# A change to a kernel

A Trainium2 kernel in raw Bass. Each change is traced through the code before it is run; then its result is given, and at the end why.

## The inputs

The reference program's inputs, by name, type and shape:

~~~text
x: float32 [4, 512, 128]
ctx_1024: float32 [4, 77, 128]
L0_xattn_Wq: float32 [128, 128]
L0_xattn_bq: float32 [128]
L0_xattn_Wk: float32 [128, 128]
L0_xattn_bk: float32 [128]
L0_xattn_Wv: float32 [128, 128]
L0_xattn_bv: float32 [128]
L0_xattn_Wo: float32 [128, 128]
L0_xattn_bo: float32 [128]
L0_ffn_w_router: float32 [8, 128]
L0_ffn_Wg: float32 [8, 256, 128]
L0_ffn_Wu: float32 [8, 256, 128]
L0_ffn_Wd: float32 [8, 128, 256]
L0_ffn_sg: float32 [256, 128]
L0_ffn_su: float32 [256, 128]
L0_ffn_sd: float32 [128, 256]
L1_attn_W_qkv: float32 [384, 128]
L1_xattn_ln_media_w: float32 [128]
L1_xattn_ln_media_b: float32 [128]
L1_xattn_ln_lat_w: float32 [128]
L1_xattn_ln_lat_b: float32 [128]
L1_xattn_Wq: float32 [128, 1024]
L1_xattn_bq: float32 [1024]
L1_xattn_Wkv: float32 [128, 2048]
L1_xattn_bkv: float32 [2048]
L1_xattn_Wout: float32 [1024, 128]
L1_xattn_bout: float32 [128]
L1_ffn_cn_w1: float32 [128, 128]
L1_ffn_cn_b1: float32 [128]
L1_ffn_cn_w2: float32 [128, 64]
L1_ffn_cn_b2: float32 [64]
L1_ffn_cn_w3: float32 [64, 32]
L1_ffn_cn_b3: float32 [32]
L1_ffn_cn_w4: float32 [32, 1]
L1_ffn_cn_b4: float32 [1]
L1_ffn_gc_w1: float32 [128, 64]
L1_ffn_gc_b1: float32 [64]
L1_ffn_gc_w2: float32 [64, 32]
L1_ffn_gc_b2: float32 [32]
L1_ffn_gc_w3: float32 [32, 1]
L1_ffn_gc_b3: float32 [1]
L1_ffn_adaptive_range: float32 [1]
~~~

## The kernel

This version passes the check below. Parts that the changes do not touch are left out, as marked.

~~~python
from contextlib import ExitStack
import concourse.bass as bass
from concourse import mybir
F32 = mybir.dt.float32
F32R = mybir.dt.float32r
U32 = mybir.dt.uint32
ACT = mybir.ActivationFunctionType
ALU = mybir.AluOpType
AX = mybir.AxisListType
P = 128
B, S, D = 4, 512, 128
NT = S // P
TILES = B * NT
CK = 77
NH = 16
DH = D // NH
DW = 64
INNER = NH * DW
# ... lines 19 to 21 left out
KEYS_PAD = KEYS + 1
KB = (KEYS + P - 1) // P
# ... lines 24 to 34 left out
LN_SCALE = 65536.0
SCALE_N = DH ** -0.5
SCALE_W = DW ** -0.5
# ... lines 38 to 80 left out
    return [range(B)] if c < CYCLES - 1 else [range(2), range(2, B)]
def early_batch(e_all, after):
    b, rest = divmod(e_all - after - EXPERTS + 1, EXPERTS)
    return b if rest == 0 and 0 <= b < B - 1 else None
def lane_a_tasks():
    t = [("xT", "A", b) for b in range(B)] + [("rb", 0), ("ctxT",)] + [("rb", b) for b in range(1, B)]
    t += [("xT", "B", 0), ("qT0", 0)]
    for tt in range(TILES):
        t += [("pT", tt, g) for g in range(3)]
        for kind, b in between0(tt):
            t += {"cT": [("cT", b)], "x": [("xT", "B", b)], "q": [("qT0", b)], "media": [("mediaT",)], "xC": [("xT", "C", b)]}.get(kind, [])
# ... lines 92 to 98 stand in the diff
            for layer in range(4):
                for b in group:
                    if (c, layer, b) == LAST_INPUT:
                        t += [("xT", "F", B - 1)]
                    t += [("cn", c, layer, b)]
                if c == 0 and layer < 3:
                    t += [("gn", layer)]
    return {key: n for n, key in enumerate(t)}
def lane_v_tasks():
    t = [("k0",), ("v0",), ("cb0",)] + [("oA", b) for b in range(B)]
    for tt in range(TILES):
        if tt:
            t += [("pv0", tt - 1)]
        for kind, b in between0(tt):
# ... lines 113 to 118 left out
        if e_all == BIAS_ROW:
            t += [("cb1",)]
    t += [("kv", 0), ("kv", 1)] + [("oD", 0, h) for h in range(2)]
    for c in range(CYCLES):
        for b in range(B):
            if c == CYCLES - 1 and b == 2:
                t += [("back", 0), ("back", 1)]
            t += [("twist", c, b)]
    t += [("back", b) for b in range(B - 2, B)]
    return {key: n for n, key in enumerate(t)}
LA, LV = lane_a_tasks(), lane_v_tasks()
# ... lines 130 to 135 stand in the diff
def step_tasks(p):
    t = {}
    if p + 2 < PAIRS:
        t[0], t[3], t[5] = [("Q", p + 2)], [("K", p + 2)], [("Kt", p + 2)]
    if p + 1 < PAIRS:
        t[6] = [("c", p + 1)]
    b, hp = divmod(p, NHP)
    if b + 1 < B and hp >= NHP - KB:
        j = hp - (NHP - KB)
        t[2] = [("V", b + 1, 2 * j)]
        t[7] = [("V", b + 1, 2 * j + 1)]
    if b == 0 and hp < NHP - KB:
        for slot, j in ((2, 2 * hp), (7, 2 * hp + 1)):
            if j < KB:
                t[slot] = [("V", 0, 2 * j + 1)]
    if p:
        t[8] = [("oT", p - 1)]
# ... lines 153 to 158 stand in the diff
        t.setdefault(9, []).append(("latT", LAT_STEPS[p]))
    return t
def splits(tasks, slot):
# ... lines 162 to 173 stand in the diff
    return {key: n for n, key in enumerate(t + EPILOGUE)}
PJ = proj_tasks()
def decoder(nc, x, ctx, wq0, bq0, wk0, bk0, wv0, bv0, wo0, bo0, w_router, w_g, w_u, w_d, s_g, s_u, s_d, w_qkv,
            med_w, med_b, lat_w, lat_b, wq1, bq1, wkv1, bkv1, wout1, bout1,
            cw1, cb1_, cw2, cb2_, cw3, cb3_, cw4, cb4_, gw1, gb1, gw2, gb2, gw3, gb3, arange, out):
    es = ExitStack()
    with es:
        def sb(name, shape, dt=F32):
            return es.enter_context(nc.sbuf_tensor(name, shape, dt))
        def sem(name):
            return es.enter_context(nc.semaphore(name))
        X_EVEN = sb("X_EVEN", [P, TILES, D])
# ... lines 186 to 189 left out
        XT = sb("XT", [P, B, S])
        Y = sb("Y", [P, B, NT, D])
        big_at = nc.sbuf_base
        BIG = sb("BIG", [P, 6656])
# ... lines 194 to 203 left out
        ident = sb("ident", [P, P])
        ones = sb("ones", [P, P])
        half_neg = sb("half_neg", [P, NT])
        lnb = sb("lnb", [P, 1])
# ... lines 208 to 253 left out
        QA = [[sb(f"QA{r}{h}", [P, S], F32R) for h in range(2)] for r in range(3)]
        KA = [[sb(f"KA{r}{h}", [P, KEYS_PAD], F32R) for h in range(2)] for r in range(3)]
        QB = [[sb(f"QB{r}{h}", [P, S], F32R) for h in range(2)] for r in range(3)]
# ... lines 257 to 263 left out
        VXA = sb("VXA", [P, 2, KB, NH, DW + 1])
        NW = HB * EXPERTS * D
        vflat = VXA[:].rearrange("p a j h d -> p (a j h d)")
# ... lines 267 to 293 left out
        QD = X_EVEN[:].rearrange("p (b t) n -> p b t n", b=B)
# ... lines 295 to 297 left out
        NSQ = 2 * NT * NH
        sums_at = 3 * NW + B * NT * (D + 1) + 2 * NT * D
        SSQ = [vflat[:, sums_at + NSQ * b:sums_at + NSQ * b + NSQ] for b in range(B - 1)] + [BIG[:, 6520:6520 + NSQ]]
        QTD = XT
# ... lines 302 to 312 left out
        PS = es.enter_context(nc.psum_tensor("PS", [P, 8, 512], F32))
        def bank_a(n):
            return PS[:, 4 + n % 2, :]
        def bank_v(n):
            return PS[:, 6 + n % 2, :]
# ... lines 318 to 320 left out
        a_full, a_free, v_full, v_free = (sem(n) for n in ("a_full", "a_free", "v_full", "v_free"))
        var_ready, rstd_ready, x_ready = sem("var_ready"), sem("rstd_ready"), sem("x_ready")
        dve_seq, act_seq = sem("dve_seq"), sem("act_seq")
# ... lines 324 to 332 left out
        vx_ones, sqq_ready, ssq_ready, lnorm_ready, pow_ready, qkn_ready, spe_ready, sp_ready, kvb_ready = (
            sem(n) for n in ("vx_ones", "sqq_ready", "ssq_ready", "lnorm_ready", "pow_ready", "qkn_ready", "spe_ready", "sp_ready", "kvb_ready"))
        pj_full, pj_free, hi_ready = (sem(n) for n in ("pj_full", "pj_free", "hi_ready"))
# ... lines 336 to 351 left out
        def _(sp):
# ... lines 353 to 393 left out
            for p in range(PAIRS):
                r = p % 3
                sp.wait_ge(pj_free, PJ["c", p] + 1)
                for h in range(2):
                    row = DW * (1 - h)
# ... lines 399 to 405 left out
        def _(pool):
            pool.memset(ident[:], 0.0).then_inc(consts, 1)
# ... lines 408 to 410 left out
            pool.memset(lnb[:], 0.5 * 11.090354888959125).then_inc(consts, 1)
# ... lines 412 to 419 left out
            pool.affine_select(out=ident[:], in_=ident[:], compare_op=ALU.not_equal, fill=1.0, base=0,
# ... lines 421 to 431 left out
            def settled(ins):
                setup[0] += 1
                ins.then_inc(setup_done, 1)
                pool.wait_ge(setup_done, setup[0])
            def last_layers():
                pool.wait_ge(cn_in, N_CN)
                settled(pool.tensor_copy(cn4[0:32, :], w4col[:, 0:1].broadcast_to([32, P])))
                settled(pool.tensor_copy(gn3[:], w4col[:, 1:2].broadcast_to([32, P])))
# ... lines 440 to 448 left out
            settled(pool.tensor_copy(bv0b[:], b0s[:, 2:3].broadcast_to([P, P])))
            for r in range(3):
                for h in range(2):
                    lo = DW * (1 - h)
                    settled(pool.memset(QB[r][h][lo:lo + DW, :].bitcast(F32), 0.0))
                    settled(pool.memset(KBt[r][h][lo:lo + DW, :].bitcast(F32), 0.0))
            for r in range(3):
                for h in range(2):
                    lo = DW * (1 - h)
                    settled(pool.memset(KBt[r][h][lo:lo + 1, :].bitcast(F32), 1.0))
# ... lines 459 to 462 left out
            def residual0(b):
                pool.wait_ge(a_full, LA["xT", "B", b] + 1)
# ... lines 465 to 494 left out
            def invert(b):
                pool.wait_ge(ssq_ready, b + 1)
                pool.tensor_tensor(SSQ[b], SSQ[b], half_neg[:, 0:1].broadcast_to([P, NSQ]), ALU.pow).then_inc(pow_ready, 1)
            pool.memset(VXv[:, :, :, D:D + 1], 1.0).then_inc(vx_ones, 1)
            for b in range(B):
                rstd(("C", b))
                if b < 2:
                    split_x(b + 2)
                if b < B - 1:
                    invert(b)
                if b == 0:
                    for n in range(3):
                        split_wide(n)
            split_wide(3)
            split_wide(4)
            rstd(("D", 0))
            rstd(("lat", 0))
            split_lat(0)
            split_wide(5)
# ... lines 514 to 519 stand in the diff
            for b in range(B):
                if b:
                    rstd(("D", b))
                    rstd(("lat", b))
                    split_lat(b)
                pool.wait_ge(x_ready, LN["lat", b] + 1)
                pool.tensor_tensor(xtile("D", b), xtile("D", b), CB1[:].unsqueeze(1).broadcast_to([P, NT, D]), ALU.add).then_inc(xr_ready, 1)
            last_layers()
            for p in range(STEPS):
                if p % NHP == 1 and p > 1:
                    rstd(("E", p // NHP - 1))
            rstd(("E", B - 1))
            for b in range(B):
                rstd(("F", b))
        @block.scalar
        def _(act):
            def evac(key, dst, rows=P, cols=512, func=ACT.Copy, shape=None, **kw):
                n = LA[key]
                act.wait_ge(a_full, n + 1)
                src = bank_a(n)[0:rows, 0:cols]
                if shape:
                    src = src.rearrange(shape[0], **shape[1])
                act.activation(dst, src, func, **kw).then_inc(a_free, 1)
# ... lines 543 to 549 left out
            for b in range(B):
                evac(("xT", "A", b), XT[:, b, :])
            for b in range(B):
                evac(("rb", b), RBv[:, b, :])
                if b == 0:
                    evac(("ctxT",), ctxT[:].rearrange("p b k -> p (b k)"), cols=B * CK)
                for j in range(NT):
                    act.wait_ge(sim_ready, NT * b + j + 1)
                    act.activation(EX[:, b % 2, j, :], EX[:, b % 2, j, :], ACT.Exp,
                                   accum_out=rsum[:, NT * b + j:NT * b + j + 1]).then_inc(exp_ready, 1)
            def input0(b):
                evac(("xT", "B", b), XT[:, b, :])
            def queries0(b):
                evac(("qT0", b), QT0[:, b, :], func=ACT.Identity, bias=b0s[:, 0:1])
            def exp0(tt):
                act.wait_ge(s0_sub, tt + 1)
                act.activation(SM[:, tt % 2, :], SM[:, tt % 2, :], ACT.Exp, scale=SCALE_N).then_inc(p0_ready, 1)
            def exp_top(b):
                act.wait_ge(dl_ready, b + 1)
                act.activation(etop[:, b, :], dl[:, b, :], ACT.Exp).then_inc(etop_ready, 1)
            input0(0)
            def split_x(b):
                act.wait_ge(a_free, LA["xT", "C", b] + 1)
# ... lines 573 to 582 left out
            for tt in range(TILES):
                if tt >= 2:
                    act.wait_ge(v_full, LV["pv0", tt - 2] + 1)
                for g in range(2):
                    evac(("pT", tt, g), PT0[:, tt % 2, 4 * g:4 * g + 4, :].rearrange("p c n -> p (c n)"))
                n = LA["pT", tt, 2]
                act.wait_ge(a_full, n + 1)
                act.activation(PT0[:, tt % 2, 8, :], bank_a(n)[:, 0:P], ACT.Copy)
                act.activation(PT0[0:chunk_rows(9), tt % 2, 9, :], bank_a(n)[0:chunk_rows(9), P:2 * P], ACT.Copy).then_inc(a_free, 1)
# ... lines 592 to 595 left out
                for kind, b in between0(tt):
                    if kind == "cT":
                        evac(("cT", b), C0T[:, b, :])
                    elif kind == "x":
                        input0(b)
                    elif kind == "q":
                        queries0(b)
                    elif kind == "media":
                        act.wait_ge(perc_in, N_PERC)
                        evac(("mediaT",), MEDT[:, :, 0:CK], cols=B * CK, shape=("p (b k) -> p b k", {"k": CK}),
                             func=ACT.Identity, scale=lnw[:, 0:1], bias=lnw[:, 1:2])
                        act.wait_ge(a_free, LA["mediaT",] + 1)
                        act.activation(MEDT[:, :, CK:CK + 1], MEDT[:, :, CK - 1:CK], ACT.Copy).then_inc(med_ready, 1)
                    elif kind == "xC":
                        evac(("xT", "C", b), XT[:, b, :])
# ... lines 611 to 614 left out
            evac(("xT", "C", B - 2), XT[:, B - 2, :])
            evac(("cT", B - 1), C0T[:, B - 1, :])
            def qkv(b):
                for t in range(NT):
                    n = LA["qkv", b, t]
                    act.wait_ge(a_full, n + 1)
                    act.activation(QD[:, b, t, :], bank_a(n)[:, 0:D], ACT.Copy)
                    act.activation(KD[:, b, t, :], bank_a(n)[:, D:2 * D], ACT.Copy)
                    act.activation(VXv[:, b, t, 0:D], bank_a(n)[:, 2 * D:3 * D], ACT.Copy).then_inc(a_free, 1)
                act.wait_ge(a_free, LA["qkv", b, NT - 1] + 1)
                if b:
                    act.wait_ge(ssq_ready, b)
                act.activation(SQ[:, 0], QD[:, b], ACT.Square).then_inc(sqq_ready, 1)
# ... lines 628 to 630 left out
            for n in range(B * EXPERTS * HB):
# ... lines 632 to 634 left out
                act.activation(SG[:, n % 4, :], PS[:, n % 2, :], ACT.Silu).then_inc(silu_ready, 1)
# ... lines 636 to 638 left out
                if n % HB == 1 and early_batch(e_all, D_INPUT) is not None:
                    b = early_batch(e_all, D_INPUT)
                    evac(("xT", "D", b), XT[:, b, :])
                if n % HB == 1 and early_batch(e_all, D_QKV) is not None:
                    qkv(early_batch(e_all, D_QKV))
# ... lines 644 to 652 left out
                if n == HB * (LAST_ROUTER + 2) - 1:
                    evac(("xT", "C", B - 1), XT[:, B - 1, :])
                    exp_top(B - 1)
            def soft_exp(b):
                act.wait_ge(qkn_ready, b + 1)
                act.activation(QD[:, b], QD[:, b], ACT.Exp).then_inc(spe_ready, 1)
                act.activation(KD[:, b], KD[:, b], ACT.Exp).then_inc(spe_ready, 1)
            def soft_ln(b):
                act.wait_ge(spe_ready, 2 * b + 2)
                act.activation(QD[:, b], QD[:, b], ACT.Ln, bias=ones[:, 0:1])
                act.activation(KD[:, b], KD[:, b], ACT.Ln, bias=ones[:, 0:1]).then_inc(sp_ready, 1)
            def latents(b):
                evac(("latT", b), LATT[:, b, :], func=ACT.Identity, scale=lnw[:, 2:3], bias=lnw[:, 3:4])
                act.wait_ge(a_free, LA["latT", b] + 1)
                act.activation(LATHI[:, b, :], LATT[:, b, :], ACT.Copy).then_inc(lathi_ready, 1)
            for b in range(2):
                soft_exp(b)
            for b in range(2):
                soft_ln(b)
            last = B - 1
            evac(("qT", 0), QTD[:, 0, :])
            evac(("qT", 1), QTD[:, 1, :])
            act.wait_ge(v_full, LV["down", B - 1, E] + 1)
            act.wait_ge(wkv_in, 16)
            split_wide(3)
# ... lines 678 to 687 stand in the diff
            def hi(key, h):
                kind, p = key
                r, hp = p % 3, p % NHP
                n = PJ[key]
                own, other = slice(DW * h, DW * h + DW), slice(DW * (1 - h), DW * (1 - h) + DW)
                act.wait_ge(pj_full, n + 1)
                if p >= 3 and kind == "Q" and h == 0:
                    act.wait_ge(sw_ready, SLOTS * (p - 2))
                if kind == "Q":
                    dsts, width, bias = (QA[r][h][own, :], QB[r][h][own, :]), S, b1s[own, 0, hp:hp + 1]
                elif kind == "K":
                    dsts, width, bias = (KA[r][h][own, 0:S], KA[r][h][other, 0:S]), S, b1s[own, 1, hp:hp + 1]
                else:
                    dsts, width, bias = (KA[r][h][own, S:KEYS_PAD], KA[r][h][other, S:KEYS_PAD]), KEYS_PAD - S, b1s[own, 1, hp:hp + 1]
                for dst in dsts:
                    act.activation(dst, PS[own, 6 + n % 2, 0:width], ACT.Identity, bias=bias).then_inc(hi_ready, 1)
            def lat_lead(b):
                act.wait_ge(pj_free, PJ["latT", b] + 1)
                act.activation(LATHI[:, b, :], LATT[:, b, :], ACT.Copy).then_inc(lathi_ready, 1)
            for key in PROLOGUE:
# ... lines 708 to 720 stand in the diff
                    g = SLOTS * p + slot
                    j = slot % KB
                    rows = min(P, KEYS - P * j)
                    act.wait_ge(sw_ready, g + 1)
                    if g >= 4:
                        act.wait_ge(pv_ready, g - 3)
# ... lines 727 to 732 stand in the diff
            for b in range(B - 1):
                evac(("xT", "F", b), FS[:, b, :])
            act.wait_ge(cn_in, N_CN)
            global_layers = ((gact1[:], 64, ACT.Gelu, 1.0 / S, gnb[0:64, 0:1]), (gact2[:], 32, ACT.Gelu, 1.0, gnb[0:32, 1:2]),
                             (gth[:], P, ACT.Tanh, 0.5, cbias[:, 1:2]))
            layers = ((H1, ACT.Gelu, 1.0, cnb[:, 0:1]), (H2, ACT.Gelu, 1.0, cnb[:, 1:2]),
                      (H3, ACT.Gelu, 1.0, cnb[:, 2:3]), (TH, ACT.Tanh, 0.5, cbias[:, 0:1]))
            for c, group, layer in [(c, group, layer) for c in range(CYCLES) for group in coupling_groups(c) for layer in range(4)]:
                dst, func, scale, bias = layers[layer]
                for b in group:
                    if (c, layer, b) == LAST_INPUT:
                        evac(("xT", "F", b), FS[:, b, :])
                    if layer == 3 and c:
                        act.wait_ge(state_ready, B * (c - 1) + b + 1)
                    evac(("cn", c, layer, b), dst[:, b, :], func=func, scale=scale, bias=bias)
                if c == 0 and layer < 3:
                    if layer == 2:
                        act.wait_ge(coef_ready, 1)
                    gdst, rows, func, scale, bias = global_layers[layer]
                    evac(("gn", layer), gdst, rows=rows, cols=B, func=func, scale=scale, bias=bias)
        @block.vector
        def _(dve):
# ... lines 755 to 783 left out
            for b in range(B):
                dve.wait_ge(rn_ready, b + 1)
                dve.tensor_tensor(DG[:, b, :].rearrange("p (t n) -> p t n", t=NT), ident[:].unsqueeze(1).broadcast_to([P, NT, P]),
                                  rn[:, NT * b:NT * b + NT].unsqueeze(2).broadcast_to([P, NT, P]), ALU.mult).then_inc(diag_ready, 1)
            def sims(b):
                for j in range(NT):
                    n = NT * b + j
                    dve.wait_ge(a_free, LA["rb", b] + 1)
# ... lines 792 to 796 left out
                    dve.tensor_tensor(EX[:, b % 2, j, :], PS[:, j, :], GX[:, n % 2, :], ALU.mult).then_inc(sim_ready, 1)
# ... lines 798 to 836 left out
            def max_sub(tt):
                r = tt % 2
                dve.wait_ge(s0_ready, tt + 1)
                scores = PS[:, 0:HG, 0:HPG * CK].rearrange("p a (h k) -> p a h k", k=CK)
                top0 = mx0[:, r, :].rearrange("p (a h) -> p a h", a=HG)
                link(dve.tensor_reduce(top0, scores, AX.X, ALU.max))
                if tt >= 2:
                    dve.wait_ge(a_full, LA["pT", tt - 2, 2] + 1)
# ... lines 845 to 888 left out
            for tt in range(TILES):
# ... lines 890 to 894 left out
                    norm_apply(("B", tt // NT - 1), Y[:, tt // NT - 1], xtile("B", tt // NT - 1))
                for kind, b in between0(tt):
                    if kind == "y":
                        y_b(b)
                    elif kind == "route":
# ... lines 900 to 902 left out
                        combine(b)
            divide0(TILES - 1)
            def gate(n):
                e_all, k = divmod(n, HB)
                dve.wait_ge(silu_ready, n + 1)
                dve.wait_ge(u_ready, n + 1)
                if e_all >= 3:
                    dve.wait_ge(v_full, LV["down", (e_all - 3) // EXPERTS, (e_all - 3) % EXPERTS] + 1)
                dve.tensor_tensor(HX[:, e_all % 3, k, :], PS[:, 2 + n % 2, :], SG[:, n % 4, :], ALU.mult).then_inc(h_ready, 1)
            def sum_squares(b):
                dve.wait_ge(sqq_ready, 2 * b + 2)
# ... lines 914 to 923 stand in the diff
                ins.then_inc(qkn_ready, 1)
            def accumulate(e_all):
                b, e = divmod(e_all, EXPERTS)
                n = LV["down", b, e]
                dve.wait_ge(v_full, n + 1)
                if e == E:
                    dve.tensor_tensor(Y[:, b], bank_v(n).rearrange("p (t d) -> p t d", t=NT), Y[:, b], ALU.add).then_inc(v_free, 1)
                else:
                    for t in range(NT):
                        ins = dve.scalar_tensor_tensor(Y[:, b, t, :], bank_v(n)[:, P * t:P * t + P], comb[:, b, t, e:e + 1],
                                                       XS["B"][:, NT * b + t, :] if e == 0 else Y[:, b, t, :], ALU.mult, ALU.add)
                    ins.then_inc(v_free, 1)
                dve.wait_ge(v_free, n + 1)
                if e == E:
                    if b == B - 1:
                        scale_qk(B - 2)
# ... lines 940 to 945 left out
            for e_all in range(B * EXPERTS):
# ... lines 947 to 950 left out
                if early_batch(e_all, D_SUMS) is not None:
                    sum_squares(early_batch(e_all, D_SUMS))
                if early_batch(e_all, D_NORMED) is not None and early_batch(e_all, D_NORMED) < B - 2:
                    scale_qk(early_batch(e_all, D_NORMED))
                if e_all == 0:
                    norm_apply(("B", B - 1), Y[:, B - 1], xtile("B", B - 1))
# ... lines 957 to 966 left out
            def gather_kv(b, kv, freed, n):
                dve.tensor_tensor(KVB[:, b, 0:D].rearrange("p (h d) -> p h d", h=NH), kv[:, 0:D].rearrange("p (h d) -> p h d", h=NH),
                                  hmask_s[:].unsqueeze(2).broadcast_to([P, NH, DH]), ALU.mult)
                dve.tensor_scalar_add(kse[:, b:b + 1], kv[:, D:D + 1], KSUM_EPS).then_inc(freed, 1)
# ... lines 971 to 984 left out
                    norm_apply(key, Y[:, b], xtile("D", b))
                else:
                    norm_apply(key, xtile("D", b), LAT[:, b])
            def latent_norm(i, b):
# ... lines 989 to 991 left out
                elif i == 1:
                    apply_d(("D", b))
                elif i == 2:
                    dve.wait_ge(x_ready, LN["D", b] + 1)
                    norm_stats(("lat", b), xtile("D", b))
                else:
                    apply_d(("lat", b))
            for b in range(2):
                n = LV["kv", b]
                dve.wait_ge(v_full, n + 1)
                gather_kv(b, bank_v(n), v_free, n)
            for h in range(2):
                n = LV["oD", 0, h]
                dve.wait_ge(v_full, n + 1)
# ... lines 1006 to 1015 stand in the diff
                r, hp = p % 3, p % NHP
                n = PJ[key]
                dve.wait_ge(hi_ready, 12 * p + {"Q": 0, "K": 4, "Kt": 8}[kind] + 2 * h + 2)
                rows, other = slice(DW * h, DW * h + DW), slice(DW * (1 - h), DW * (1 - h) + DW)
                if kind == "Q":
                    lead, dst, width, bias = QA[r][h][rows, :], QA[r][h][other, :], S, b1s[rows, 0, hp:hp + 1]
                elif kind == "K":
                    lead, dst, width, bias = KA[r][h][rows, 0:S], KBt[r][h][rows, 0:S], S, b1s[rows, 1, hp:hp + 1]
                else:
                    width = KEYS_PAD - S
                    lead, dst, bias = KA[r][h][rows, S:KEYS_PAD], KBt[r][h][rows, S:KEYS_PAD], b1s[rows, 1, hp:hp + 1]
                ins = dve.scalar_tensor_tensor(dst, PS[rows, 6 + n % 2, 0:width], bias, lead.bitcast(F32), ALU.add, ALU.subtract)
                if h == 1:
                    ins.then_inc(pj_free, 1)
            def value(key):
                _, b, u = key
                n = PJ[key]
# ... lines 1033 to 1036 left out
                dve.wait_ge(pj_full, n + 1)
                dve.tensor_copy(VXA[0:rows, b % 2, j, 8 * half:8 * half + 8, 0:DW],
                                PS[0:rows, 6 + n % 2, :].rearrange("p (h d) -> p h d", h=8)).then_inc(pj_free, 1)
            def c_rows(key):
                p = key[1]
                n = PJ[key]
                dve.wait_ge(pj_full, n + 1)
                if p >= 2:
                    dve.wait_ge(c_in[(p - 2) % 3], 32 * ((p - 2) // 3 + 1))
                dve.tensor_scalar_mul(crow[:, p % 2, :], PS[0:2 * NT, 6 + n % 2, 0:P], -1.0).then_inc(pj_free, 1)
            def task(key):
                kind = key[0]
                n = PJ[key]
                if kind == "V":
# ... lines 1051 to 1056 stand in the diff
                elif kind == "oD":
                    _, b, h = key
                    dve.wait_ge(pj_full, n + 1)
                    quotient_d(b, h, PS[:, 6 + n % 2, :]).then_inc(pj_free, 1)
                    dve.wait_ge(pj_free, n + 1)
                elif kind == "latT":
                    dve.wait_ge(pj_full, n + 1)
                    dve.tensor_scalar(LATT[:, key[1], :], PS[:, 6 + n % 2, :], lnw[:, 2:3], lnw[:, 3:4], ALU.mult, ALU.add).then_inc(pj_free, 1)
                elif kind == "oT":
                    dve.wait_ge(pj_full, n + 1)
                    dve.tensor_copy(OT[:, key[1] % NHP, :], PS[:, 6 + n % 2, :]).then_inc(pj_free, 1)
                else:
                    b = key[1]
                    dve.wait_ge(pj_full, n + 1)
                    dve.wait_ge(xr_ready, B + b + 1)
                    dve.tensor_tensor(Y[:, b], PS[:, 6 + n % 2, :].rearrange("p (t d) -> p t d", t=NT), xtile("D", b), ALU.add).then_inc(pj_free, 1)
            def maxima(p, u):
# ... lines 1074 to 1076 left out
                if m < NT:
                    dve.tensor_reduce(mxm[:, p % 2, h, m:m + 1], PS[:, 2 + g % 2, :], AX.X, ALU.max).then_inc(mu_free, 1)
                else:
                    dve.tensor_reduce(mxt[:, p % 2, h, :], PS[:, 2 + g % 2, 0:NT * (KEYS_PAD - S)].rearrange("p (t k) -> p t k", t=NT),
# ... lines 1081 to 1083 left out
            def head_out(head):
                p, h = divmod(head, 2)
                b = p // NHP
                o = PS[:, 4 + head % 2, 0:NT * (DW + 1)].rearrange("p (t d) -> p t d", t=NT)
                dve.wait_ge(pv_ready, KB * (head + 1))
                link(dve.reciprocal(rden[:, head % 2, :], o[:, :, DW]))
                if p >= 2:
                    dve.wait_ge(pj_full, PJ["oT", p - 2] + 1)
                dve.tensor_tensor(CT[:, p % 2, :, DW * h:DW * h + DW], o[:, :, 0:DW],
                                  rden[:, head % 2, :].unsqueeze(2).broadcast_to([P, NT, DW]), ALU.mult).then_inc(on_ready, 1)
            for key in PROLOGUE:
                if key[0] == "max":
                    maxima(0, key[1])
# ... lines 1097 to 1104 stand in the diff
                tasks = step_tasks(p)
                for slot in range(SLOTS):
                    if p + 1 < PAIRS:
                        for u in MAX_UNITS.get(slot, []):
                            maxima(p + 1, u)
                    if slot == 0 and p:
                        head_out(2 * p - 1)
                    if slot == KB:
# ... lines 1113 to 1118 stand in the diff
                        b = p // NHP - 1
                        if slot == 7:
                            dve.wait_ge(pj_free, PJ["yE", b] + 1)
                            norm_stats(("E", b), Y[:, b])
                        elif slot == 8:
                            norm_apply(("E", b), Y[:, b], xtile("E", b))
                    for key in tasks.get(slot, []):
                        if key[0] not in ("Q", "K", "Kt"):
                            task(key)
            head_out(2 * PAIRS - 1)
            task(EPILOGUE[0])
# ... lines 1130 to 1134 left out
            dve.wait_ge(pj_free, PJ["yE", B - 1] + 1)
            norm_stats(("E", B - 1), Y[:, B - 1])
            norm_apply(("E", B - 1), Y[:, B - 1], xtile("E", B - 1))
            for b in range(B):
                dve.wait_ge(a_free, LA["xT", "F", b] + 1)
                dve.tensor_reduce(gsum[:, b:b + 1], FS[:, b, :], AX.X, ALU.add).then_inc(gs_ready, 1)
            dve.wait_ge(a_free, LA["gn", 2] + 1)
# ... lines 1142 to 1151 left out
            for c in range(CYCLES):
                for b in range(B):
# ... lines 1154 to 1156 left out
                    dve.wait_ge(a_free, LA["cn", c, 3, b] + 1)
# ... lines 1158 to 1167 left out
        def _(pe):
            def lane_a(key, emit):
                n = LA[key]
                if n >= 2:
                    pe.wait_ge(a_free, n - 1)
# ... lines 1173 to 1184 left out
            def transposes(srcs, rows=P):
                def emit(bank):
                    for n, src in enumerate(srcs):
                        ins = pe.transpose(bank[0:src.shape[1], rows * n:rows * n + rows], src, ident[0:rows, 0:rows])
# ... lines 1189 to 1193 left out
            for b in range(B):
                pe.wait_ge(x_in[b], 16)
                lane_a(("xT", "A", b), transposes(tiles_of(xtile("0", b))))
            def dots(b):
                pe.wait_ge(diag_ready, b + 1)
                lane_a(("rb", b), lambda bank: mm(bank, ones[:], DG[:, b, :]))
                pe.wait_ge(a_free, LA["xT", "A", b] + 1)
                for j in range(NT):
                    if b:
                        pe.wait_ge(sim_ready, NT * (b - 1) + j + 1)
                    mm(PS[:, j, :], XT[:, b, P * j:P * j + P], XT[:, b, :]).then_inc(dots_ready, 1)
# ... lines 1205 to 1213 left out
            def context0():
                pe.wait_ge(ctx_in, 16)
                lane_a(("ctxT",), transposes([ctx_sb[:, b, :] for b in range(B)], rows=CK))
                pe.wait_ge(a_free, LA["ctxT",] + 1)
# ... lines 1218 to 1232 left out
            def input0(b):
                pe.wait_ge(x_ready, LN["A", b] + 1)
                lane_a(("xT", "B", b), transposes(tiles_of(xtile("A", b))))
            def queries0(b):
                pe.wait_ge(a_free, LA["xT", "B", b] + 1)
                lane_a(("qT0", b), lambda bank: mm(bank, wq0s[:], XT[:, b, :]))
            def input_c(b):
                pe.wait_ge(x_ready, LN["B", b] + 1)
                lane_a(("xT", "C", b), transposes(tiles_of(xtile("B", b))))
            def route(b):
                pe.wait_ge(a_free, LA["xT", "C", b] + 1)
# ... lines 1244 to 1249 left out
            def scores0(tt):
                b, t = divmod(tt, NT)
                pe.wait_ge(a_free, LA["qT0", b] + 1)
# ... lines 1253 to 1256 left out
                for g in range(HG):
                    rows = slice(P // HG * g, P // HG * (g + 1))
                    ins = mm(PS[:, g, 0:HPG * CK], QT0[rows, b, P * t:P * t + P], KBD[rows, b].rearrange("p h k -> p (h k)"))
# ... lines 1260 to 1264 left out
            def weigh0(tt):
                b = tt // NT
                pe.wait_ge(a_free, LA["pT", tt, 2] + 1)
# ... lines 1268 to 1279 left out
            def y_b(b):
                pe.wait_ge(a_free, LA["cT", b] + 1)
# ... lines 1282 to 1289 left out
            for tt in range(TILES):
# ... lines 1291 to 1295 left out
                for kind, b in between0(tt):
                    if kind == "cT":
                        c_t(b)
                    elif kind == "x":
                        input0(b)
                    elif kind == "q":
                        queries0(b)
                    elif kind == "y":
                        y_b(b)
                    elif kind == "media":
                        pe.wait_ge(x_ready, LN["media", 0] + 1)
                        lane_a(("mediaT",), transposes([ctxn[:, b, :] for b in range(B)], rows=CK))
                    elif kind == "xC":
                        input_c(b)
                    elif kind == "route":
# ... lines 1311 to 1315 left out
            def up(e_all):
# ... lines 1317 to 1322 left out
                for k in range(HB):
# ... lines 1324 to 1326 left out
                    product(PS[:, n % 2, :], UPHI[:, 0, HB * e + k, :], UPLO[:, 0, HB * e + k, :], *parts).then_inc(g_ready, 1)
                    if n >= 2:
                        pe.wait_ge(h_ready, n - 1)
                    product(PS[:, 2 + n % 2, :], UPHI[:, 1, HB * e + k, :], UPLO[:, 1, HB * e + k, :], *parts).then_inc(u_ready, 1)
# ... lines 1331 to 1348 left out
            def input_d(b):
                pe.wait_ge(x_ready, LN["C", b] + 1)
                lane_a(("xT", "D", b), transposes(tiles_of(xtile("C", b))))
            def qkv(b):
                pe.wait_ge(a_free, LA["xT", "D", b] + 1)
                pe.wait_ge(vx_ones, 1)
                for t in range(NT):
                    lane_a(("qkv", b, t), lambda bank: mm(bank[:, 0:3 * D], XT[:, b, P * t:P * t + P], wqkvT[:].rearrange("p k n -> p (k n)")))
# ... lines 1357 to 1360 left out
            for e_all in range(B * EXPERTS):
# ... lines 1362 to 1371 left out
                if early_batch(e_all, D_QKV) is not None:
                    qkv(early_batch(e_all, D_QKV))
            def turn_q(b):
                pe.wait_ge(sp_ready, b + 1)
                lane_a(("qT", b), transposes([QD[:, b, t, :] for t in range(NT)]))
# ... lines 1377 to 1380 left out
            def latents(b):
                pe.wait_ge(x_ready, LN["lat", b] + 1)
                lane_a(("latT", b), transposes(tiles_of(LAT[:, b])))
            def half_d(b, h, bank):
                for t in range(2):
                    tt = 2 * h + t
                    ins = mm(bank[:, (D + NH) * t:(D + NH) * (t + 1)], QTD[:, b, P * tt:P * tt + P], KVB[:, b, :])
                return ins
            for b in range(2):
                turn_q(b)
                lane_v(("kv", b), lambda bank: sum_kv(b, bank))
            pe.wait_ge(a_free, LA["qT", 0] + 1)
            pe.wait_ge(kvb_ready, 1)
            for h in range(2):
                lane_v(("oD", 0, h), lambda bank: half_d(0, h, bank))
            input_d(B - 1)
            qkv(B - 1)
            latents(0)
            pe.wait_ge(v_free, LV["oD", 0, 1] + 1)
            pe.wait_ge(silu_ready, B * EXPERTS * HB)
            pe.wait_ge(wide_lo, 5)
            def s_wide(p, slot):
                g = SLOTS * p + slot
                h, j = divmod(slot, KB)
# ... lines 1405 to 1411 stand in the diff
                    pe.wait_ge(pw_ready, g - 1)
                dst = PS[0:rows, g % 2, :]
                mm(dst, KA[r][h][:, P * j:P * j + rows], QA[r][h][:], stop=False)
                mm(dst, KBt[r][h][:, P * j:P * j + rows], QB[r][h][:], start=False).then_inc(sw_ready, 1)
            def pv(g):
                p, slot = divmod(g, SLOTS)
                h, j = divmod(slot, KB)
                b, hp = divmod(p, NHP)
                head = 2 * p + h
                rows = min(P, KEYS - P * j)
                pe.wait_ge(pw_ready, g + 1)
                if j == 0 and head >= 2:
                    pe.wait_ge(on_ready, head - 1)
                if j == 0 and hp == 0 and h == 0:
                    pe.wait_ge(pj_free, PJ["V", b, 2 * KB - (1 if b else 2)] + 1)
                if j == 0 and h == 0 and p == NHP // 2:
                    pe.wait_ge(pj_free, PJ["V", 0, 2 * KB - 1] + 1)
                for t in range(NT):
                    ins = mm(PS[:, 4 + head % 2, (DW + 1) * t:(DW + 1) * (t + 1)], PX[0:rows, g % 4, P * t:P * t + P],
                             VXA[0:rows, b % 2, j, 2 * hp + h, :], start=j == 0 and t == 0, stop=j == KB - 1, skip_group_check=True)
                ins.then_inc(pv_ready, 1)
            def max_unit(p, u):
                h, m = divmod(u, 5)
                g, r = 10 * p + u, p % 3
                if u == 0:
                    pe.wait_ge(hi_ready, 12 * (p + 1))
                    pe.wait_ge(pj_free, PJ["Kt", p] + 1)
                if g >= 2:
                    pe.wait_ge(mu_free, g - 1)
                if m < NT:
                    mm(PS[:, 2 + g % 2, :], QA[r][h][:, P * m:P * m + P], KA[r][h][:, 0:S]).then_inc(mu_full, 1)
                else:
                    w = KEYS_PAD - S
                    for t in range(NT):
                        ins = mm(PS[:, 2 + g % 2, w * t:w * t + w], QA[r][h][:, P * t:P * t + P], KA[r][h][:, S:KEYS_PAD])
                    ins.then_inc(mu_full, 1)
            def task(key):
                n = PJ[key]
                if n >= 2:
                    pe.wait_ge(pj_free, n - 1)
                bank = PS[:, 6 + n % 2, :]
                kind = key[0]
                if kind in ("Q", "K", "Kt"):
# ... lines 1455 to 1457 left out
                    if kind == "Q":
                        ins = product(bank, WQHI[:, cols], WQLO[:, cols], LATHI[:, b, :], LATLO[:, b, :])
                    elif kind == "K":
                        ins = product(bank, WKVHI[:, cols], WKVLO[:, cols], LATHI[:, b, :], LATLO[:, b, :])
                    else:
                        ins = product(bank[:, 0:KEYS_PAD - S], WKVHI[:, cols], WKVLO[:, cols], MEDHI[:, b, :], MEDLO[:, b, :])
                elif kind == "V":
                    _, b, u = key
                    pe.wait_ge(latlo_ready, b + 1)
                    pe.wait_ge(wide_lo, 7)
                    j, half = divmod(u, 2)
                    cols = slice(INNER + 512 * half, INNER + 512 * half + 512)
# ... lines 1470 to 1480 stand in the diff
                    b = key[1]
                    pe.wait_ge(x_ready, LN["lat", b] + 1)
                    for t in range(NT):
                        ins = pe.transpose(bank[:, P * t:P * t + P], LAT[:, b, t, :], ident[:])
                elif kind == "c":
                    p = key[1]
                    pe.wait_ge(cm_ready, 2 * (p + 1))
                    ins = pe.transpose(bank[0:2 * NT, 0:P], cmx[:, p % 2].rearrange("p h t -> p (h t)"), ident[:])
                elif kind == "oT":
                    p = key[1]
                    pe.wait_ge(on_ready, 2 * (p + 1))
                    for t in range(NT):
                        ins = pe.transpose(bank[:, P * t:P * t + P], CT[:, p % 2, t, :], ident[:])
                else:
                    b = key[1]
                    pe.wait_ge(pj_free, PJ["oT", NHP * b + NHP - 1] + 1)
                    for t in range(NT):
                        for c in range(NHP):
                            ins = mm(bank[:, P * t:P * t + P], OT[:, c, P * t:P * t + P], wout1s[:, c, :], start=c == 0, stop=c == NHP - 1)
                ins.then_inc(pj_full, 1)
# ... lines 1501 to 1510 stand in the diff
                tasks = step_tasks(p)
                for slot in range(SLOTS):
                    s_wide(p, slot)
                    if p + 1 < PAIRS:
                        for u in MAX_UNITS.get(slot, []):
                            max_unit(p + 1, u)
                    if SLOTS * p + slot:
                        pv(SLOTS * p + slot - 1)
                    for key in tasks.get(slot, []):
                        task(key)
            pv(SLOTS * STEPS - 1)
            task(EPILOGUE[0])
            def input_f(b):
                pe.wait_ge(x_ready, LN["E", b] + 1)
                lane_a(("xT", "F", b), transposes(tiles_of(xtile("E", b))))
# ... lines 1526 to 1536 left out
            for c, group, layer in [(c, group, layer) for c in range(CYCLES) for group in coupling_groups(c) for layer in range(4)]:
                w, src = layers[layer]
                if c == 0 and layer == 3:
                    pe.wait_ge(pj_free, len(PJ))
                for b in group:
                    if (c, layer, b) == LAST_INPUT:
                        input_f(b)
                        pe.wait_ge(a_free, LA["xT", "F", b] + 1)
                    elif c == 0 and layer == 0:
                        pe.wait_ge(a_free, LA["xT", "F", b] + 1)
                    if layer == 0 and c:
                        pe.wait_ge(state_ready, B * (c - 1) + b + 1)
                    if layer:
                        pe.wait_ge(a_free, LA["cn", c, layer - 1, b] + 1)
# ... lines 1551 to 1553 left out
                if c == 0 and layer < 3:
# ... lines 1555 to 1557 left out
                    else:
                        pe.wait_ge(a_free, LA["gn", layer - 1] + 1)
# ... lines 1560 to 1597 left out
~~~

## The check

Each version is built for the chip and then run in the instruction-level simulator with its race detector on. The run must end, and the outputs must be finite and agree with the reference within bounds. A version can fail by a data race, a semaphore race, a deadlock, NaN or inf, wrong values, a read of memory that it has not written, or a refusal by the build. The simulator fills memory that was never written with NaN and refuses most reads of bytes that still belong to an earlier tile.

## Change 1, to the kernel above

~~~diff
--- before.py
+++ after.py
@@ -92,7 +92,7 @@
     t += [("xT", "C", B - 2), ("cT", B - 1), ("xT", "C", B - 1)]
     for b in range(B - 1):
         t += [("xT", "D", b)] + [("qkv", b, i) for i in range(NT)]
-    t += [("qT", 0), ("qT", 1), ("xT", "D", B - 1)] + [("qkv", B - 1, i) for i in range(NT)] + [("latT", 0), ("qT", 2), ("qT", 3)]
+    t += [("qT", 0), ("qT", 1), ("xT", "D", B - 1)] + [("qkv", B - 1, i) for i in range(NT)] + [("latT", 0)]
     t += [("xT", "F", b) for b in range(B - 1)]
     for c in range(CYCLES):
         for group in coupling_groups(c):
@@ -130,6 +130,8 @@
 SLOTS = 2 * KB
 STEPS = PAIRS
 MAX_UNITS = {0: [0], 1: [1, 2], 2: [3, 4], 3: [5, 6], 4: [7], 5: [8, 9]}
+SOFT_EXP_STEP, SOFT_LN_STEP, SCALE_STEP = (0, 7), (1, 3), (0, 4)
+KV_STEPS = {(1, 8): 2, (2, 8): 3}
 OD_STEPS = {(0, 8): (1, 0), (0, 9): (1, 1), (2, 9): (2, 0), (3, 9): (2, 1), (5, 9): (3, 0), (6, 9): (3, 1)}
 LAT_STEPS = {1: 1, 4: 2, 7: 3}
 NORM_STEPS = {(p, slot): (i, b) for p, b in LAT_STEPS.items() for i, slot in enumerate((1, 3, 4, 6))}
@@ -153,6 +155,8 @@
     if b and hp == 0:
         t[9] = [("yE", b - 1)]
     for slot in range(8, SLOTS):
+        if (p, slot) in KV_STEPS:
+            t.setdefault(slot, []).extend([("qT", KV_STEPS[p, slot]), ("kv", KV_STEPS[p, slot])])
         if (p, slot) in OD_STEPS:
             t.setdefault(slot, []).append(("oD",) + OD_STEPS[p, slot])
     if p in LAT_STEPS:
@@ -162,12 +166,12 @@
     now = [(key, 0) for key in tasks.get(slot, []) if key[0] in ("Q", "K", "Kt")]
     return ([(key, 1) for key in tasks.get(slot - 1, []) if key[0] in ("Q", "K")] + now
             + [(key, 1) for key, _ in now if key[0] == "Kt"])
-PROLOGUE = ([("Q", 0), ("K", 0), ("Kt", 0), ("soft",), ("V", 0, 0), ("max", 0), ("max", 1), ("V", 0, 2), ("max", 2), ("max", 3),
-             ("V", 0, 4), ("max", 4), ("max", 5), ("V", 0, 6), ("max", 6), ("max", 7), ("V", 0, 8), ("max", 8), ("max", 9),
-             ("qT", 2), ("c", 0), ("kv", 2), ("Q", 1), ("qT", 3), ("K", 1), ("kv", 3), ("Kt", 1)])
+PROLOGUE = ([("Q", 0), ("K", 0), ("Kt", 0), ("V", 0, 0), ("max", 0), ("max", 1), ("Q", 1), ("V", 0, 2), ("max", 2), ("max", 3),
+             ("K", 1), ("V", 0, 4), ("max", 4), ("max", 5), ("Kt", 1), ("V", 0, 6), ("max", 6), ("max", 7), ("V", 0, 8),
+             ("max", 8), ("max", 9), ("c", 0)])
 EPILOGUE = [("oT", PAIRS - 1), ("yE", B - 1)]
 def proj_tasks():
-    t = [key for key in PROLOGUE if key[0] not in ("max", "soft", "qT")]
+    t = [key for key in PROLOGUE if key[0] != "max"]
     for p in range(STEPS):
         for slot in range(SLOTS):
             t += step_tasks(p).get(slot, [])
@@ -514,6 +518,7 @@
             split_wide(6)
             pool.wait_ge(v_full, LV["down", B - 1, E] + 1)
             settled(pool.memset(VXA[:, 0, :, :, DW:DW + 1], 1.0))
+            invert(B - 1)
             pool.wait_ge(pj_full, PJ["kv", B - 1] + 1)
             settled(pool.memset(VXA[:, 1, :, :, DW:DW + 1], 1.0))
             pool.wait_ge(v_free, LV["cb1",] + 1)
@@ -678,10 +683,6 @@
             split_wide(4)
             evac(("xT", "D", last), XT[:, last, :])
             qkv(last)
-            act.wait_ge(ssq_ready, B)
-            act.activation(SSQ[last], SSQ[last], ACT.Ln, scale=LN_SCALE).then_inc(act_seq, 1)
-            act.wait_ge(act_seq, 1)
-            act.activation(SSQ[last], SSQ[last], ACT.Exp, scale=-0.5, bias=lnb[:]).then_inc(lnorm_ready, 1)
             split_wide(5)
             split_wide(6)
             latents(0)
@@ -708,13 +709,6 @@
                 if key[0] in ("Q", "K", "Kt"):
                     for h in range(2):
                         hi(key, h)
-                elif key[0] == "soft":
-                    for b in range(2, B):
-                        soft_exp(b)
-                    for b in range(2, B):
-                        soft_ln(b)
-                elif key[0] == "qT":
-                    evac(key, QTD[:, key[1], :])
             for p in range(STEPS):
                 tasks = step_tasks(p)
                 for slot in range(SLOTS):
@@ -727,6 +721,12 @@
                     act.activation(PX[0:rows, g % 4, :], PS[0:rows, g % 2, :], ACT.Exp, scale=SCALE_W).then_inc(pw_ready, 1)
                     for key, h in splits(tasks, slot):
                         hi(key, h)
+                    if (p, slot) == SOFT_EXP_STEP:
+                        for b in range(2, B):
+                            soft_exp(b)
+                    if (p, slot) == SOFT_LN_STEP:
+                        for b in range(2, B):
+                            soft_ln(b)
                     if slot == 1 and p - 1 in LAT_STEPS:
                         lat_lead(LAT_STEPS[p - 1])
             act.wait_ge(on_ready, 2 * PAIRS)
@@ -914,10 +914,7 @@
                 link(dve.tensor_reduce(SSQ[b], SQ.rearrange("p a t (h d) -> p (a t h) d", d=DH), AX.X, ALU.add))
                 dve.tensor_scalar_max(SSQ[b], SSQ[b], L2_EPS ** 2).then_inc(ssq_ready, 1)
             def scale_qk(b):
-                if b < B - 1:
-                    dve.wait_ge(pow_ready, b + 1)
-                else:
-                    dve.wait_ge(lnorm_ready, 1)
+                dve.wait_ge(pow_ready, b + 1)
                 for a, x in enumerate((QD, KD)):
                     x = x[:, b].rearrange("p t (h d) -> p (t h) d", d=DH)
                     ins = dve.tensor_tensor(x, x, SSQ[b][:, NT * NH * a:NT * NH * (a + 1)].unsqueeze(2).broadcast_to([P, NT * NH, DH]), ALU.mult)
@@ -1006,10 +1003,9 @@
                 quotient_d(0, h, bank_v(n)).then_inc(v_free, 1)
                 dve.wait_ge(v_free, n + 1)
             latent_norm(0, 0)
-            sum_squares(B - 1)
             latent_norm(1, 0)
             latent_norm(2, 0)
-            scale_qk(B - 1)
+            sum_squares(B - 1)
             latent_norm(3, 0)
             def lo(key, h):
                 kind, p = key
@@ -1051,6 +1047,9 @@
                     value(key)
                 elif kind == "c":
                     c_rows(key)
+                elif kind == "qT":
+                    dve.wait_ge(pj_full, n + 1)
+                    dve.tensor_copy(QTD[:, key[1], :], PS[:, 6 + n % 2, :]).then_inc(pj_free, 1)
                 elif kind == "kv":
                     dve.wait_ge(pj_full, n + 1)
                     gather_kv(key[1], PS[:, 6 + n % 2, :], pj_free, n)
@@ -1097,8 +1096,6 @@
                 elif key[0] in ("Q", "K", "Kt"):
                     for h in range(2):
                         lo(key, h)
-                elif key[0] in ("soft", "qT"):
-                    continue
                 else:
                     task(key)
             for p in range(STEPS):
@@ -1113,6 +1110,8 @@
                         head_out(2 * p)
                     for key, h in splits(tasks, slot - 1):
                         lo(key, h)
+                    if (p, slot) == SCALE_STEP:
+                        scale_qk(B - 1)
                     if (p, slot) in NORM_STEPS:
                         latent_norm(*NORM_STEPS[p, slot])
                     if p % NHP == 1 and p > 1:
@@ -1405,7 +1404,7 @@
                 r, rows = p % 3, min(P, KEYS - P * j)
                 if g == 0:
                     pe.wait_ge(setup_done, N_E_OPERANDS)
-                    pe.wait_ge(a_free, LA["qT", B - 1] + 1)
+                    pe.wait_ge(a_free, LA["latT", 0] + 1)
                 if slot == 0:
                     pe.wait_ge(c_in[r], 32 * (p // 3 + 1))
                 if g >= 2:
@@ -1470,11 +1469,18 @@
                     rows = min(P, KEYS - P * j)
                     hi, lo = (LATHI[:, b, P * j:P * j + P], LATLO[:, b, P * j:P * j + P]) if j < NT else (MEDHI[:, b, 0:CK], MEDLO[:, b, 0:CK])
                     ins = product(bank[0:rows, :], hi, lo, WKVHI[:, cols], WKVLO[:, cols])
+                elif kind == "qT":
+                    pe.wait_ge(sp_ready, key[1] + 1)
+                    for t in range(NT):
+                        ins = pe.transpose(bank[:, P * t:P * t + P], QD[:, key[1], t, :], ident[:])
                 elif kind == "kv":
                     ins = sum_kv(key[1], bank)
                 elif kind == "oD":
                     _, b, h = key
-                    pe.wait_ge(a_free, LA["qT", b] + 1)
+                    if b == 1:
+                        pe.wait_ge(a_free, LA["qT", b] + 1)
+                    else:
+                        pe.wait_ge(pj_free, PJ["qT", b] + 1)
                     pe.wait_ge(kvb_ready, b + 1)
                     ins = half_d(b, h, bank)
                 elif kind == "latT":
@@ -1501,10 +1507,6 @@
             for key in PROLOGUE:
                 if key[0] == "max":
                     max_unit(0, key[1])
-                elif key[0] == "soft":
-                    continue
-                elif key[0] == "qT":
-                    turn_q(key[1])
                 else:
                     task(key)
             for p in range(STEPS):
~~~

### Trace

1. Hunks in order.
- `lane_a_tasks` drops ("qT",2) and ("qT",3), so later lane-A indices fall by 2.
- New tables: SOFT_EXP_STEP (0,7), SOFT_LN_STEP (1,3), SCALE_STEP (0,4), KV_STEPS {(1,8): 2, (2,8): 3}.
- `step_tasks` appends qT and kv for batches 2 and 3 to slot 8 of steps 1 and 2.
- PROLOGUE loses soft, qT and kv; Q1, K1 and Kt1 move earlier. `proj_tasks` filters only "max".
- Pool gains `invert(B - 1)` before its wait on `PJ["kv", B - 1]`.
- ACT loses the Ln/Exp on SSQ[3], and the soft and qT work of the prologue; soft_exp and soft_ln go into the step loop.
- DVE: `scale_qk` always waits `pow_ready`; `sum_squares(3)` moves after `latent_norm(2, 0)`; `scale_qk(3)` goes to step 0 slot 4; a qT copy from PS bank 6/7 to QTD is new.
- PE: the g == 0 wait becomes latT 0; qT becomes a pj task; oD waits on `pj_free` for batches 2 and 3.

2. Constants. DW is 64, NH 16. SLOTS = 2 * KB; slots 8 and 9 are the last ones and KEYS is about S + CK = 589, so KB = 5 and SLOTS = 10. The KEYS line is left out, but `dsts` widths S and KEYS_PAD - S agree with it.

3. Lane A. Both PE and ACT look up `LA[key]`, and the bank comes from n, so the shift is consistent. Sequence at the seam: qT 0, qT 1, xT D 3, four qkv, latT 0, then xT F. PE emits `turn_q(0)`, `turn_q(1)`, `input_d(B - 1)`, `qkv(B - 1)`, `latents(0)`; ACT evacuates in the same order. Among printed lines, no use of LA["qT", 2] or LA["qT", 3] remains: the g == 0 wait and the oD wait were two of them, and oD now takes the lane-A branch only for b == 1. Closed for the printed lines.

4. Does DVE free pj banks in the order of PJ? In the prologue both walk one list. Step 1, slot 8: [oT 0, qT 2, kv 2], slot 9: [latT 1]. DVE runs `task(key)` over the same lists, with lo(Kt) at DVE slot 6 before c. The order agrees. In step 2: oT 1, qT 3, kv 3, then slot 9 oD (2,0). The kv 2 gather is in step 1 and kvb 2 is ready by then. Order is sound.

5. Is the new DVE qT copy legal? DVE reads PSUM fp32 and writes SBUF; XT is fp32. PE wrote the bank by transpose, `pj_full` n + 1 covers it. QTD[:, 3] aliases XT[:, 3], last read by qkv(3) on PE; the Trainium skill's TensorE page says matmuls start and complete in program order, so the later transpose's increment covers those reads. Closed by `dve.wait_ge(pj_full, n + 1)`.

6. The inverse of SSQ[3]. `sum_squares(3)` on DVE waits `sqq_ready` 8, which ACT supplies in `qkv(last)`. It gives `ssq_ready` 4. Pool's `invert(3)` waits `ssq_ready` 4, then raises `pow_ready` to 4. DVE at step 0 slot 4 waits `pow_ready` 4. SSQ[3] is BIG[6520:6648], NSQ = 128, inside 6656. Pool on SBUF is legal and the form matches invert 0 to 2. `lnorm_ready` loses both its increment and its only printed wait, so nothing is left hanging there. No cycle here: DVE reaches `sum_squares(3)` without needing pow 4.

7. The soft chain. `scale_qk(3)` at (0,4) raises `qkn_ready` to 4; ACT at (0,7) waits 3 and 4. PE and DVE reach slot 4 without ACT's slot 7. ACT then gives `spe_ready`, and at (1,3) `sp_ready` to 4; PE's qT 2 at (1,8) waits 3. In isolation this flows.

8. Now the wait that was left where it stood. Pool, in order:
- `settled(pool.memset(VXA[:, 0, ...]))`
- `invert(B - 1)`
- `pool.wait_ge(pj_full, PJ["kv", B - 1] + 1)`
- `settled(pool.memset(VXA[:, 1, ...]))`
- `pool.wait_ge(v_free, LV["cb1",] + 1)`
- `for b in range(B): if b: rstd(("D", b)); rstd(("lat", b)); split_lat(b)`.

Before the change, kv 3 was in the prologue, so Pool passed before step 0 finished its start. Now PJ["kv", 3] is emitted by PE at step 2 slot 8. Question: does anything before that need Pool's later work?

9. DVE's side. LAT_STEPS = {1: 1, ...} is unchanged, so NORM_STEPS holds (1,1): (0,1), (1,3): (1,1), (1,4): (2,1), (1,6): (3,1). At step 1 slot 1 DVE runs `latent_norm(0, 1)`, whose lines are left out. At step 1 slot 3 it runs `elif i == 1: apply_d(("D", b))` with b = 1, which ends in `norm_apply(key, Y[:, b], xtile("D", b))`. That apply needs the reciprocal deviation of ("D", 1), computed by Pool's `rstd(("D", 1))`. Its only printed call is in the loop of step 8, after the kv 3 wait. For batch 0, `rstd(("D", 0))` and `rstd(("lat", 0))` stand before `split_wide(5)`, so batch 0 passes. The bodies of rstd and norm_apply are left out; the semaphore `rstd_ready` beside `var_ready` and `x_ready` is what pairs them.

10. Could PE still get to step 2 slot 8 while DVE stands at step 1 slot 3? DVE at slot 3 has already run `maxima(2, 5)` and `maxima(2, 6)`, so `mu_free` is 27. PE at step 1 slot 4 issues unit 7, g = 27, waiting `mu_free` 26: passes. Slot 5: unit 8, g = 28, waits 27: passes. Unit 9, g = 29, waits 28, which needs `maxima(2, 7)` at DVE slot 4. That is after the blocked apply. PE stops in step 1 slot 5.

11. The cycle therefore: Pool waits for kv 3 from PE; PE at step 1 slot 5 waits for `mu_free` from DVE; DVE at step 1 slot 3 waits for Pool's rstd of ("D", 1). ACT soon starves on `sw_ready`. No other engine supplies `pj_full`, and no timing breaks the cycle: each engine's queue is in order. Were the apply not to wait, it would read a value Pool has not written, but the semaphores named leave little room for that.

12. Remaining places, briefly. The g == 0 wait on `LA["latT", 0]` is satisfied by ACT's `latents(0)`, ahead of the prologue. `setup_done` is compared with N_E_OPERANDS, whose line is left out; were it to count the VXA[:, 1] memset, PE would stall even at g = 0, again a hang. Q1, K1, Kt1 early: `hi` waits on `sw_ready` only for p >= 3, and buffers r = 1 are fresh; `lo` for Q1 waits `hi_ready` 14 and 16, which ACT reaches in the same list order. V(0, *) writes VXA half 0, already written before kv 2 and 3 in the old prologue; the alias offset is left out.

13. Weighing. The kv move delayed a Pool wait past the step where DVE needs Pool's later output. It holds on every schedule and precedes any output, so it ranks above the unseen aliases. The forecast is a hang in step 1 of the wide attention, with Pool on `pj_full`, DVE on the batch-1 normalisation and PE on `mu_free`.

Verdict before the run: it deadlocks (chance of passing: 4 in 100).

### Result

The version deadlocked.

~~~text
DeadlockException: Deadlock detected!
simulate(): machine quiescent with 46 timeline(s) still parked — deadlock:
  core 0 I-1225: parked on SemWait { wait: SyncWait { sync_type: semaphore, id: 159, ant_name: Some("pj_full"), wait_mode: sem_ge_imm, wait_value: Some(24), wait_reg: None }, receive_overhead_ns: 8 }
  core 0 I-148: parked on SemWait { wait: SyncWait { sync_type: semaphore, id: 160, ant_name: Some("pj_free"), wait_mode: sem_ge_imm, wait_value: Some(25), wait_reg: None }, receive_overhead_ns: 0 }
  core 0 I-4203: parked on SemWait { wait: SyncWait { sync_type: semaphore, id: 117, ant_name: Some("rstd_ready"), wait_mode: sem_ge_imm, wait_value: Some(16), wait_reg: None }, receive_overhead_ns: 7 }
[cut]
~~~

## Trying a fix

Steps 8 to 11 found it. `rstd_ready` 16 is likely DVE's batch-1 apply; `pj_full` 24 is ACT at `Kt` 3, `pj_free` 25 is SP at `c` 2. The rest is cut. Pool's kv wait must follow both batch-1 `rstd` calls, yet precede `split_lat(1)`.

~~~diff
--- before.py
+++ after.py
@@ -520,6 +520,4 @@
             settled(pool.memset(VXA[:, 0, :, :, DW:DW + 1], 1.0))
             invert(B - 1)
-            pool.wait_ge(pj_full, PJ["kv", B - 1] + 1)
-            settled(pool.memset(VXA[:, 1, :, :, DW:DW + 1], 1.0))
             pool.wait_ge(v_free, LV["cb1",] + 1)
             for b in range(B):
@@ -527,4 +525,7 @@
                     rstd(("D", b))
                     rstd(("lat", b))
+                    if b == 1:
+                        pool.wait_ge(pj_full, PJ["kv", B - 1] + 1)
+                        settled(pool.memset(VXA[:, 1, :, :, DW:DW + 1], 1.0))
                     split_lat(b)
                 pool.wait_ge(x_ready, LN["lat", b] + 1)
~~~

Pool now serves `rstd` for D 1 and lat 1 in step 1, so DVE and PE can reach kv 3 at step 2 slot 8. `V` of batch 1 first needs `latlo_ready` 2 at step 3 slot 2, which still follows the memset. The order of `setup_done` increments is likely unchanged. The remaining risk is an alias in left-out lines, such as `KD` or `LAT`, that the later qT and kv work now meets; a pass is more likely. Chance of passing: 77 in 100.

The patched version passed the check.

The pass confirms that Pool's wait closed the cycle, and no alias fault appeared; the patched version was not run on a chip. The patch cures the fault and keeps the change, but `split_lat(1)` still waits for kv 3, as it did behind the old wait. "yet precede `split_lat(1)`" is not required by a printed line: PE reaches batch-1 `pv` only in step 8, after batch 2's norm in step 4, so just after it was likely another place.

## Why change 1 failed

The rule comes from the code: engine queues run in order, so a wait must not stand ahead of work that its own producer needs before it can raise the awaited count. In the passing kernel, kv 3 in PROLOGUE protected the same Pool line. The cycle lies in the program's own semaphores, so a chip would hang too (not run); the Trainium skill's hang page lists unsatisfiable waits as a cause.

The trace in hindsight. The forecast was right, and steps 8 to 11 reached the real cycle. Step 11 is false in "ACT soon starves on `sw_ready`": ACT parks at Kt 3, since `s_wide` comes before the max units in slot 5. Step 12 is false in "V(0, *) writes VXA half 0, already written before kv 2 and 3 in the old prologue": only the even units were; the odd ones came in steps 0 to 2.

Step 9 rested on the left-out `rstd` and `norm_apply`; the printed wait on `rstd_ready` supports it. Step 12's doubt over N_E_OPERANDS is settled: PE went past g = 0, and the patched version passes with the memset later still. The VXA alias doubt closes only for the simulator.

To carry over. When a task is moved later on one engine, list every wait on its completion count on the other engines, and check that no work queued behind such a wait is needed before the task's new place.
